# Moving the carry of the first orientation's sum into the middle of the second orientation's accumulation, with held-back sums, an earlier take of y and a split duplication of the step sizes

A Trainium2 kernel in raw Bass, reviewed for correctness before it was run.

## The reference

~~~python
import numpy as np
import jax
import jax.numpy as jnp
def _softmax(x, axis=-1):
    return jax.nn.softmax(x, axis=axis)
def _gelu(x):
    return jax.nn.gelu(x, approximate=True)
def _silu(x):
    return jax.nn.silu(x)
def _sigmoid(x):
    return jax.nn.sigmoid(x)
def _layernorm(x, axis=-1, eps=1e-05):
    m = jnp.mean(x, axis=axis, keepdims=True)
    v = jnp.var(x, axis=axis, keepdims=True)
    return (x - m) / jnp.sqrt(v + eps)
def _scatter_add(tgt, idx, src, axis=0):
    return tgt.at[idx].add(src)
def _segment_sum(src, seg, n):
    return jax.ops.segment_sum(src, seg, n)
kernel_name = 'mk_conv_preact_d2_conv_nhwc768_r2_3e757d'
def setup_inputs(seed: int=0):
    np.random.seed(seed)
    _w = jnp.asarray
    def _rec_inputs():
        import jax
        import jax.numpy as jnp
        _gk = jax.random.key(seed)
        x = -0.0004039 + 1 * jax.random.normal(jax.random.fold_in(_gk, 1), (4, 32, 32, 384), jnp.float32)
        return x
    x = _rec_inputs()
    def _L0_conv_setup():
        import jax, jax.numpy as jnp
        import numpy as np
        B_, H_, W_, DM = (4, 32, 32, 384)
        DI = int(0.5 * DM)
        N = 16
        R = -(-DM // 16)
        K = 4
        def selective_scan(xs, dts, As, Bs, Cs, Dsk):
            u = jnp.moveaxis(xs, -1, 0)
            d = jnp.moveaxis(dts, -1, 0)
            Bt = jnp.moveaxis(Bs, -1, 0)
            Ct = jnp.moveaxis(Cs, -1, 0)
            def step(h, inp):
                u_t, d_t, B_t, C_t = inp
                dA = jnp.exp(d_t[..., None] * As)
                h = h * dA + (d_t * u_t)[..., None] * B_t[:, :, None, :]
                y = jnp.einsum('bkcn,bkn->bkc', h, C_t)
                return (h, y)
            h0 = jnp.zeros(u.shape[1:] + (As.shape[-1],), u.dtype)
            _, ys = jax.lax.scan(step, h0, (u, d, Bt, Ct))
            ys = jnp.moveaxis(ys, 0, -1)
            return ys + Dsk[None, :, :, None] * xs
        key = jax.random.key(seed)
        ks = jax.random.split(key, 8)
        s = lambda i, shape, sc=0.02: jax.random.normal(ks[i], shape, jnp.float32) * sc
        return dict(x=jax.random.normal(ks[0], (B_, H_, W_, DM), jnp.float32), in_proj_w=s(1, (2 * DI, DM)), conv_w=s(2, (DI, 1, 3, 3)), conv_b=jnp.zeros((DI,), jnp.float32), x_proj_w=s(3, (K, R + 2 * N, DI)), dt_projs_w=s(4, (K, DI, R)), dt_projs_b=s(5, (K, DI)), A_logs=jnp.log(jnp.tile(jnp.arange(1, N + 1, dtype=jnp.float32)[None, :], (K * DI, 1))), Ds=jnp.ones((K * DI,), jnp.float32), out_norm_g=jnp.ones((DI,), jnp.float32), out_norm_b=jnp.zeros((DI,), jnp.float32), out_proj_w=s(6, (DM, DI)))
    _L0_conv_all = _L0_conv_setup()
    _L0_conv_in = {k: v for k, v in _L0_conv_all.items() if k in ('in_proj_w', 'conv_w', 'conv_b', 'x_proj_w', 'dt_projs_w', 'dt_projs_b', 'A_logs', 'Ds', 'out_norm_g', 'out_norm_b', 'out_proj_w')}
    del _L0_conv_all
    def _L1_conv_setup():
        import jax, jax.numpy as jnp
        import numpy as np
        B, H, W, C = (32, 32, 32, 384)
        E = 4
        TOPK = 2
        HD = int(C * 0.25)
        key = jax.random.key(seed)
        ks = jax.random.split(key, 7)
        x = jax.random.normal(ks[0], (B, H, W, C), dtype=jnp.float32)
        router_w = jax.random.normal(ks[1], (E, C), dtype=jnp.float32) * 0.02
        router_b = jnp.zeros((E,), dtype=jnp.float32)
        fc1_w = jax.random.normal(ks[2], (E, HD, C), dtype=jnp.float32) * (1.0 / np.sqrt(C))
        fc1_b = jax.random.normal(ks[3], (E, HD), dtype=jnp.float32) * 0.01
        fc2_w = jax.random.normal(ks[4], (E, C, HD), dtype=jnp.float32) * (1.0 / np.sqrt(HD))
        fc2_b = jax.random.normal(ks[5], (E, C), dtype=jnp.float32) * 0.01
        return {'x': x, 'router_w': router_w, 'router_b': router_b, 'fc1_w': fc1_w, 'fc1_b': fc1_b, 'fc2_w': fc2_w, 'fc2_b': fc2_b}
    _L1_conv_all = _L1_conv_setup()
    _L1_conv_in = {k: v for k, v in _L1_conv_all.items() if k in ('router_w', 'router_b', 'fc1_w', 'fc1_b', 'fc2_w', 'fc2_b')}
    del _L1_conv_all
    return {'x': x, 'L0_conv_in_proj_w': _L0_conv_in['in_proj_w'], 'L0_conv_conv_w': _L0_conv_in['conv_w'], 'L0_conv_conv_b': _L0_conv_in['conv_b'], 'L0_conv_x_proj_w': _L0_conv_in['x_proj_w'], 'L0_conv_dt_projs_w': _L0_conv_in['dt_projs_w'], 'L0_conv_dt_projs_b': _L0_conv_in['dt_projs_b'], 'L0_conv_A_logs': _L0_conv_in['A_logs'], 'L0_conv_Ds': _L0_conv_in['Ds'], 'L0_conv_out_norm_g': _L0_conv_in['out_norm_g'], 'L0_conv_out_norm_b': _L0_conv_in['out_norm_b'], 'L0_conv_out_proj_w': _L0_conv_in['out_proj_w'], 'L1_conv_router_w': _L1_conv_in['router_w'], 'L1_conv_router_b': _L1_conv_in['router_b'], 'L1_conv_fc1_w': _L1_conv_in['fc1_w'], 'L1_conv_fc1_b': _L1_conv_in['fc1_b'], 'L1_conv_fc2_w': _L1_conv_in['fc2_w'], 'L1_conv_fc2_b': _L1_conv_in['fc2_b']}
def reference(x, L0_conv_in_proj_w, L0_conv_conv_w, L0_conv_conv_b, L0_conv_x_proj_w, L0_conv_dt_projs_w, L0_conv_dt_projs_b, L0_conv_A_logs, L0_conv_Ds, L0_conv_out_norm_g, L0_conv_out_norm_b, L0_conv_out_proj_w, L1_conv_router_w, L1_conv_router_b, L1_conv_fc1_w, L1_conv_fc1_b, L1_conv_fc2_w, L1_conv_fc2_b):
    import jax
    import jax.numpy as jnp
    def _L0_conv_ref(x, in_proj_w, conv_w, conv_b, x_proj_w, dt_projs_w, dt_projs_b, A_logs, Ds, out_norm_g, out_norm_b, out_proj_w):
        import jax, jax.numpy as jnp
        import numpy as np
        B_, H_, W_, DM = (4, 32, 32, 384)
        DI = int(0.5 * DM)
        N = 16
        R = -(-DM // 16)
        K = 4
        def selective_scan(xs, dts, As, Bs, Cs, Dsk):
            u = jnp.moveaxis(xs, -1, 0)
            d = jnp.moveaxis(dts, -1, 0)
            Bt = jnp.moveaxis(Bs, -1, 0)
            Ct = jnp.moveaxis(Cs, -1, 0)
            def step(h, inp):
                u_t, d_t, B_t, C_t = inp
                dA = jnp.exp(d_t[..., None] * As)
                h = h * dA + (d_t * u_t)[..., None] * B_t[:, :, None, :]
                y = jnp.einsum('bkcn,bkn->bkc', h, C_t)
                return (h, y)
            h0 = jnp.zeros(u.shape[1:] + (As.shape[-1],), u.dtype)
            _, ys = jax.lax.scan(step, h0, (u, d, Bt, Ct))
            ys = jnp.moveaxis(ys, 0, -1)
            return ys + Dsk[None, :, :, None] * xs
        B, H, W, _ = x.shape
        L = H * W
        xz = x @ in_proj_w.T
        xh, z = jnp.split(xz, 2, axis=-1)
        xc = jnp.transpose(xh, (0, 3, 1, 2))
        xc = jax.lax.conv_general_dilated(xc, conv_w, (1, 1), 'SAME', feature_group_count=DI)
        xc = jax.nn.silu(xc + conv_b[None, :, None, None])
        x_flat = xc.reshape(B, DI, L)
        x_t = jnp.transpose(xc, (0, 1, 3, 2)).reshape(B, DI, L)
        x_hwwh = jnp.stack([x_flat, x_t], 1)
        xs = jnp.concatenate([x_hwwh, jnp.flip(x_hwwh, -1)], 1)
        x_dbl = jnp.einsum('bkdl,kcd->bkcl', xs, x_proj_w)
        dts, Bs, Cs = jnp.split(x_dbl, [R, R + N], axis=2)
        dts = jnp.einsum('bkrl,kdr->bkdl', dts, dt_projs_w)
        dts = jax.nn.softplus(dts + dt_projs_b[None, :, :, None])
        As = -jnp.exp(A_logs).reshape(K, DI, N)
        out_y = selective_scan(xs, dts, As, Bs, Cs, Ds.reshape(K, DI))
        inv_y = jnp.flip(out_y[:, 2:4], -1)
        wh_y = jnp.transpose(out_y[:, 1].reshape(B, DI, W, H), (0, 1, 3, 2)).reshape(B, DI, L)
        invwh_y = jnp.transpose(inv_y[:, 1].reshape(B, DI, W, H), (0, 1, 3, 2)).reshape(B, DI, L)
        y = out_y[:, 0] + inv_y[:, 0] + wh_y + invwh_y
        y = jnp.transpose(y, (0, 2, 1)).reshape(B, H, W, DI)
        mu = y.mean(-1, keepdims=True)
        var = y.var(-1, keepdims=True)
        y = (y - mu) / jnp.sqrt(var + 1e-05) * out_norm_g + out_norm_b
        y = y * jax.nn.silu(z)
        return y @ out_proj_w.T
    def _L1_conv_ref(x, router_w, router_b, fc1_w, fc1_b, fc2_w, fc2_b):
        import jax, jax.numpy as jnp
        import numpy as np
        B, H, W, C = (32, 32, 32, 384)
        E = 4
        TOPK = 2
        HD = int(C * 0.25)
        b, h, w, c = x.shape
        xt = x.reshape(b, h * w, c)
        logits = jnp.einsum('bsc,ec->bse', xt, router_w) + router_b
        probs = jax.nn.softmax(logits, axis=-1)
        topk_w, topk_idx = jax.lax.top_k(probs, TOPK)
        topk_w = topk_w / (jnp.sum(topk_w, axis=-1, keepdims=True) + 1e-08)
        combine = jnp.sum(jax.nn.one_hot(topk_idx, E, dtype=xt.dtype) * topk_w[..., None], axis=-2)
        hmid = jax.nn.gelu(jnp.einsum('bsc,ehc->bseh', xt, fc1_w) + fc1_b, approximate=False)
        hw = hmid * combine[..., None]
        out = jnp.einsum('bseh,ech->bsc', hw, fc2_w)
        out = out + jnp.einsum('bse,ec->bsc', combine, fc2_b)
        return out.reshape(b, h, w, c)
    def _gn(v, G=32, eps=1e-05):
        B_, H_, W_, C_ = v.shape
        g = v.reshape(B_, H_, W_, G, C_ // G)
        m = jnp.mean(g, axis=(1, 2, 4), keepdims=True)
        s = jnp.var(g, axis=(1, 2, 4), keepdims=True)
        return ((g - m) / jnp.sqrt(s + eps)).reshape(v.shape)
    def _ln_c(v, eps=1e-06):
        m = jnp.mean(v, axis=-1, keepdims=True)
        s = jnp.var(v, axis=-1, keepdims=True)
        return (v - m) / jnp.sqrt(s + eps)
    def _ln_t(v, eps=1e-05):
        m = jnp.mean(v, axis=-1, keepdims=True)
        s = jnp.var(v, axis=-1, keepdims=True)
        return (v - m) / jnp.sqrt(s + eps)
    def _to_tokens(v):
        B_, H_, W_, C_ = v.shape
        return v.reshape(B_, H_ * W_, C_)
    def _from_tokens(t, like):
        return t.reshape(like.shape)
    x = x + _L0_conv_ref(_gn(x), L0_conv_in_proj_w, L0_conv_conv_w, L0_conv_conv_b, L0_conv_x_proj_w, L0_conv_dt_projs_w, L0_conv_dt_projs_b, L0_conv_A_logs, L0_conv_Ds, L0_conv_out_norm_g, L0_conv_out_norm_b, L0_conv_out_proj_w)
    x = x + _L1_conv_ref(_gn(x), L1_conv_router_w, L1_conv_router_b, L1_conv_fc1_w, L1_conv_fc1_b, L1_conv_fc2_w, L1_conv_fc2_b)
    return x
_drawn_inputs = setup_inputs
def setup_inputs(seed=0):
    import zlib
    import numpy as np
    out = dict(_drawn_inputs(seed))
    spreads = {'L0_conv_conv_b': (0.0, 0.1),
     'L0_conv_Ds': (1.0, 0.6),
     'L0_conv_out_norm_g': (1.0, 0.2),
     'L0_conv_out_norm_b': (0.0, 0.314),
     'L1_conv_router_b': (0.0, 0.1)}
    factors = {'L0_conv_x_proj_w': 64.0,
     'L0_conv_dt_projs_w': 64.0,
     'L0_conv_dt_projs_b': 64.0,
     'L0_conv_A_logs': 64.0,
     'L1_conv_fc1_b': 8.0,
     'L1_conv_fc2_b': 8.0}
    for name, (base, spread) in spreads.items():
        noise = np.random.default_rng([zlib.crc32(name.encode()), seed]).standard_normal(out[name].shape)
        drawn = base * np.exp(spread * noise) if base else spread * noise
        out[name] = jnp.asarray(drawn.astype(out[name].dtype))
    for name, factor in factors.items():
        out[name] = (out[name] * factor).astype(out[name].dtype)
    return out
~~~

## The kernel before

This version passed the check below.

Parts that the change does not touch are left out, as marked.

~~~python
from contextlib import ExitStack
import concourse.bass as bass
from concourse import mybir
F32 = mybir.dt.float32
BF16 = mybir.dt.bfloat16
ALU = mybir.AluOpType
ACT = mybir.ActivationFunctionType
AX_X = mybir.AxisListType.X
P = 128
BATCH = 4
HW = 32
L = HW * HW
C = 384
NC = C // P
GN_GROUPS = 32
DI = 192
HALF = DI - P
N = 16
R = 24
DIRS = 4
KIND = 3
PAIRS = BATCH // 2
TT = L // P
PAD = HW + 2
EXPERTS = 4
HID = 96
BANK = 512
PIECES = 3
PR = 32
KEPT = ("wout", "gam", "bet", "wr", "rb", "b1", "b2", "spread", "eyeb", "wdt", "apar", "dpar", "mask", "ones")
PROJ = 4
UNITS = 4 * BATCH
CG = 3
NP = N // 2
STEPS = NP * CG
BLK = 8
RING = 4
CROWS = 3
TRIPLES = 4
LAG = 7
ROUNDS = 3
AHEAD = 2
LN2 = 0.693147
LOG_MAX = 80.0
Y_STORED = 16 * 3
LAST_U = UNITS - 1
KINDS = (2, 0, 1)
XD = ((0, 2, 1, 3), (0, 1, 2, 3))
def need(eng, semaphore, value):
    if isinstance(value, int) and value <= 0:
        return
    eng.wait_ge(semaphore, value)
def neighbours(chunk):
    assert C // GN_GROUPS <= P
    return [c for c in range(NC) if abs(c - chunk) <= 1]
def halves():
    return [slice(q * BANK, (q + 1) * BANK) for q in range(L // BANK)]
def unit_of(u):
    return u // 4, u // 2 % 2, u % 2
def chunks_of(u):
    order = [("Z", ch) for ch in range(4)] + [("BT", 0)]
    if u % 2 == 0:
        order += [("UT", ch) for ch in range(4)]
    return order + [("DUP", i) for i in range(4)]
CHUNK = {}
for _u in range(UNITS):
    for _what in chunks_of(_u):
        CHUNK[(_u, *_what)] = len(CHUNK)
def chunk_slot(what, i):
    return {"Z": 0, "BT": 4, "UT": 5, "DUP": 16}[what] + i
def u_load(b, what):
    return 3 * b + ("flat", "turned", "skip").index(what)
def by_block(t):
    return t.rearrange("p (j k) -> p k j", k=BLK)
def turned_from(t):
    return t.rearrange("p (j k w) -> p k w j", k=BLK, w=HW)
def turned_to(t):
    return t.rearrange("p (k w j) -> p k w j", k=BLK, w=HW)
def load_rows(sp, d, keep, shared, u):
    b, o, s = unit_of(u)
# ... lines 81 to 83 left out
def load_u(sp, d, keep, shared, b, what):
    part = slice(b % 2 * HALF, (b % 2 + 1) * HALF)
    src = d["u"][b // 2] if what == "skip" else d["ub"][b // 2, ("flat", "turned").index(what)]
    sp.dma_start(keep["u01"][:], src[b % 2]).then_inc(shared["u_in"], 16)
    for lh in range(2):
        dst, rest = keep["u2"][lh * HALF:(lh + 1) * HALF], src[2, part]
        if what == "skip":
            sp.dma_start(dst, rest[:, halves()[lh]]).then_inc(shared["u_in"], 16)
        else:
            sp.dma_start(dst.rearrange("c (k j) -> c k j", k=BLK),
                         rest.rearrange("c (k r j) -> c k r j", k=BLK, r=2)[:, :, lh]).then_inc(shared["u_in"], 16)
def round_cols(r):
    return slice(r * BANK, (r + 1) * BANK)
def tokens(t, blk):
    return t[:, blk * P:(blk + 1) * P]
class Units:
    def __init__(self, nc, ctx, keep, ys, shared):
        def sb(name, shape, dt=F32):
            return ctx.enter_context(nc.sbuf_tensor("m_" + name, shape, dt))
        def sem(name):
            return ctx.enter_context(nc.semaphore("m_" + name))
# ... lines 105 to 108 left out
        self.lnz = flat["y1"][:, 0:ROUNDS * BANK]
        self.dup = (ys["y1"], sb("dup", [P, CG, L]))
        self.wz = flat["y1"][:, ROUNDS * BANK:]
        self.ut = sb("ut", [P, BLK, DI])
        self.dtut = sb("dtut", [P, 2, BLK, DI])
        self.bt = sb("bt", [P, 2, N, BLK])
        self.amin = sb("amin", [P, UNITS // BATCH * STEPS])
        self.aneg = sb("aneg", [P, UNITS // BATCH * STEPS])
        self.dsum = sb("dsum", [P, 2])
        self.dd = keep["area"][:].rearrange("p a l -> p (a l)").rearrange("p (n k j) -> p n k j", n=N, k=BLK)
        self.pm = ctx.enter_context(nc.psum_tensor("m_pm", [P, BANK], F32))
# ... lines 120 to 136 left out
        self.b_row = sem("b_row")
        self.dup_in = [sem(f"dup_in{g}") for g in range(CG)]
    def build_d(self, eng, tt, u, piece):
        eng.wait_ge(self.chunk_taken, CHUNK[u, "BT", 0] + 1)
        need(eng, self.b_row, STEPS * (u - 1) + 6 * (piece + 1) if u else 0)
        rows_n = slice(4 * piece, 4 * piece + 4)
        shape = [P, 4 * BLK, HALF]
        tt(self.dd[:, rows_n].rearrange("p n k j -> p (n k) j"),
           self.bt[:, u % 2, rows_n].rearrange("p n k -> p (n k)").unsqueeze(2).broadcast_to(shape),
           self.keep["mask"][:].unsqueeze(1).broadcast_to(shape), ALU.mult).then_inc(self.d_odd if piece % 2 else self.d_even, 1)
    def double(self, sp, u, groups):
        for g in groups:
            sp.wait_ge(self.chunk_taken, CHUNK[u, "DUP", 1 if g < 2 else 3] + 1)
# ... lines 150 to 152 left out
    def chunk(self, pe, u, what, i):
        b, o, s = unit_of(u)
        pm, rows, u01, u2, eye = self.pm, self.keep["rows"], self.keep["u01"], self.keep["u2"], self.keep["eye"]
        need(pe, self.chunk_taken, CHUNK[u, what, i])
        if what == "Z":
            pe.wait_ge(self.shared["rows_in"], 16 * 2 * (u + 1))
            for x in range(2):
                mm = pe.matmul(pm[:, x * DI:(x + 1) * DI], tokens(rows[0:R + 1], 2 * i + x), self.keep["wdt"][:, o + 2 * s],
                               start=True, stop=True)
        if what == "BT":
            for blk in range(BLK):
                mm = pe.transpose(pm[:, blk * N:(blk + 1) * N], tokens(rows[PR:PR + N], blk), eye[PR:PR + N, PR:PR + N])
        if what == "UT":
            pe.wait_ge(self.shared["u_in"], 16 * 3 * (u_load(b, ("flat", "turned")[o]) + 1))
            for lh in range(2):
                part = slice(lh * HALF, (lh + 1) * HALF)
                for x in range(2):
                    blk = 2 * i + x
                    pe.matmul(pm[part, x * DI + P:(x + 1) * DI], u2[part, blk * HALF:(blk + 1) * HALF], eye[part, part],
                              start=True, stop=True)
                mm = pe.transpose(pm[:, lh * DI:lh * DI + P], tokens(u01[:], 2 * i + lh), eye[:])
        if what == "DUP":
            pe.wait_ge(self.dt_ready, ROUNDS * (u + 1))
            r, chans = i % 2, slice(0, P) if i < 2 else slice(P, DI)
            here = slice(r * HALF, (r + 1) * HALF)
            for blk in range(BLK):
                mm = pe.transpose(pm[0:chans.stop - chans.start, blk::BLK], self.dt_of[here, blk, chans], eye[here, here])
        mm.then_inc(self.chunk_done, 1)
    def take_chunk(self, act, u, what, i):
# ... lines 182 to 195 left out
        if what == "DUP":
            cols = halves()[i % 2]
            if i < 2:
                nc.scalar.copy(self.dup[u % 2][HALF:P, 1, cols], pm[HALF:P])
            dst, src = self.dup[u % 2][0:HALF, 0 if i < 2 else 2, cols], pm[0:HALF]
        nc.scalar.copy(dst, src).then_inc(self.chunk_taken, 1)
    def exponent(self, act, u, part):
        nc, zs, ez = self.nc, self.zs, self.ez
        if part == 0:
            act.wait_ge(self.chunk_taken, CHUNK[u, "Z", 3] + 1)
            nc.scalar.activation(ez, zs, ACT.Abs).then_inc(self.abs_ready, 1)
        if part == 1:
            act.wait_ge(self.abs_ready, u + 1)
            nc.scalar.activation(ez, ez, ACT.Exp, scale=-1.0).then_inc(self.exp_ready, 1)
        if part == 2:
            act.wait_ge(self.exp_ready, u + 1)
            nc.scalar.activation(self.wz, ez, ACT.Identity, bias=1.0).then_inc(self.w_ready, 1)
    def build_rows(self, act, u, piece, lo, hi):
        if lo == 0:
            act.wait_ge(self.chunk_taken, CHUNK[u, "BT", 0] + 1)
            need(act, self.b_row, STEPS * (u - 1) + 6 * (piece + 1) if u else 0)
        for at in range(lo, min(hi, 4 * BLK)):
            n, blk = 4 * piece + at // BLK, at % BLK
            row = self.nc.scalar.activation(self.dd[:, n, blk], self.keep["mask"][:], ACT.Identity,
                                            scale=self.bt[:, u % 2, n, blk:blk + 1])
# ... lines 221 to 228 left out
class Norm:
    def __init__(self, nc, ctx, keep, ys):
        def sb(name, shape):
            return ctx.enter_context(nc.sbuf_tensor("n_" + name, shape, F32))
        def sem(name):
            return ctx.enter_context(nc.semaphore("n_" + name))
# ... lines 235 to 269 left out
    def spread_of(self, dve):
        for t in range(TT):
            for b in range(2):
                last = self.nc.vector.bn_aggr(self.mv[:, t, b], self.st[:, t, b])
        last.then_inc(self.stat_ready, 1)
    def root(self, act, pair):
        act.wait_ge(self.eps_ready, 1)
# ... lines 277 to 283 left out
    def normalise(self, act, pair):
        act.wait_ge(self.shift_ready, pair + 1)
        for t in range(TT):
            for b in range(2):
                last = self.nc.scalar.activation(self.yt[:, t, b], self.yt[:, t, b], ACT.Identity,
                                                 scale=self.scale[:, t, b:b + 1], bias=self.shift[:, t, b:b + 1])
            last.then_inc(self.normal, 1)
    def gate(self, dve, pair, half):
        ts = slice(half * TT // 2, (half + 1) * TT // 2)
# ... lines 293 to 303 left out
def head(nc, d, keep, keep_from, ys, m, shared):
    with ExitStack() as ctx:
        def sb(name, shape, dt=F32):
            return ctx.enter_context(nc.sbuf_tensor("h_" + name, shape, dt))
        def sem(name):
            return ctx.enter_context(nc.semaphore("h_" + name))
# ... lines 310 to 331 left out
        big = [ctx.enter_context(nc.psum_tensor(f"h_big{i}", [P, L], F32)) for i in range(2)]
        pz = [ctx.enter_context(nc.psum_tensor(f"h_pz{i}", [P, BANK], F32)) for i in range(2)]
        pst = ctx.enter_context(nc.psum_tensor("h_pst", [P, BANK], F32))
# ... lines 335 to 359 left out
        U_STORED = 16 * KIND
# ... lines 361 to 436 left out
        def _(pe):
            pe.wait_ge(weights_in["eye"], 16)
            def big_for(*use):
                at = order.index(use)
# ... lines 441 to 550 left out
        def _(act):
# ... lines 552 to 562 left out
            def fill_xpad(pair, kind):
# ... lines 564 to 566 left out
                nc.scalar.copy(xpad[:, kind, 1:HW + 1, 1:HW + 1],
                               big_of("X", pair, kind)[:].rearrange("p (h w) -> p h w", h=HW)).then_inc(xpad_ready, 1)
            def silu_z(pair, tiles):
                for t in tiles:
# ... lines 571 to 587 left out
            def take_xd(pair, at):
# ... lines 589 to 592 left out
                if o:
                    nc.scalar.copy(turned_to(dst[0:3 * PR]), turned_from(src[0:3 * PR]))
                    nc.scalar.copy(dst[3 * PR:P].rearrange("p (w h) -> p w h", w=HW),
                                   src[3 * PR:P, :].rearrange("p (h w) -> p w h", h=HW)).then_inc(xd_taken, 1)
                else:
                    nc.scalar.copy(dst[0:3 * PR].rearrange("p (k j) -> p k j", k=BLK), by_block(src[0:3 * PR]))
# ... lines 599 to 658 left out
        def convolve(eng, pair, kind, taps=range(9)):
            eng.wait_ge(weights_in["conv_p"], 16)
            eng.wait_ge(xpad_ready, pair * KIND + KINDS.index(kind) + 1)
            need(eng, xb_ready, 2 * KIND * (pair - 1) + 2 * KINDS.index(kind) + 2 if pair else 0)
            out = acc[:, kind].rearrange("p (h w) -> p h w", h=HW)
            for tap in taps:
                view = xpad[:, kind, tap // 3:tap // 3 + HW, tap % 3:tap % 3 + HW]
                w = conv_p[:, kind, tap:tap + 1]
                if tap == 0:
# ... lines 668 to 672 left out
        def _(dve):
            chain = ctx.enter_context(nc.semaphore("h_chain"))
# ... lines 675 to 680 left out
            def channel_stats(b):
                for c in range(NC):
                    dve.wait_ge(xt_ready, b * NC + c + 1)
                    for h, q in enumerate(halves()):
                        last = nc.vector.bn_stats(st[:, c, h], xt[b % 2][:, c, q])
                    link(last)
                    last = nc.vector.bn_aggr(mv[:, b, c], st[:, c].rearrange("p a s -> p (a s)"))
                last.then_inc(chan_stats, 1)
            def about_group(b):
                dve.wait_ge(chan_stats, b + 1)
# ... lines 691 to 695 left out
            def normalise(b):
# ... lines 697 to 699 left out
                for c in range(NC):
                    last = nc.vector.tensor_scalar(xn[b % 2][:, c], xt[b % 2][:, c], gmean[:, b, c:c + 1],
                                                   rstd[:, b, c:c + 1], ALU.subtract, ALU.mult)
                last.then_inc(xn_ready, 1)
            channel_stats(0)
            about_group(0)
# ... lines 706 to 739 left out
        def _(pool):
            nc.gpsimd.memset(xpad[:], 0.0).then_inc(borders, 1)
            pool.wait_ge(shared["kept_in"], 16 * len(KEPT))
            pool.wait_ge(turned, NC * BATCH)
            for piece in range(2):
                m.build_d(pool, nc.gpsimd.tensor_tensor, 0, piece)
def scan(nc, d, keep, ys, m, norm, shared):
    with ExitStack() as ctx:
        def sb(name, shape, dt=F32):
            return ctx.enter_context(nc.sbuf_tensor("s_" + name, shape, dt))
        def sem(name):
            return ctx.enter_context(nc.semaphore("s_" + name))
        eye, u01, u2 = (keep[k] for k in ("eye", "u01", "u2"))
        m.wz = sb("wz", [P, ROUNDS * BANK])[:]
        zs, ez, wz, pm, dd, dtut = m.zs, m.ez, m.wz, m.pm, m.dd, m.dtut
        aneg, dsum, dup = m.aneg, m.dsum, m.dup
        a = sb("a", [P, RING, L])
        h = sb("h", [P, TRIPLES * CG, L])
        crow = sb("crow", [P, CROWS, L])
        y01, y2 = ys["y01"], ys["y2"]
        pb = ctx.enter_context(nc.psum_tensor("s_pb", [P, 2, L], F32))
        py = ctx.enter_context(nc.psum_tensor("s_py", [P, L], F32))
        py2 = ctx.enter_context(nc.psum_tensor("s_py2", [P, BANK], F32))
# ... lines 763 to 770 left out
        hc_ready = sem("hc_ready")
        y_added = sem("y_added")
        y_taken = sem("y_taken")
        y_carried = sem("y_carried")
        block = ctx.enter_context(nc.Block())
        LAST = UNITS * STEPS
        U_LOADED = 16 * 3
# ... lines 778 to 782 left out
        def _(sp):
            def load_crow(n):
                u = n // NP
                b, o, s = unit_of(u)
                need(sp, hc_ready, 2 * (n - CROWS + 1))
                for par in range(2):
                    row = d["xd"][b, o, 3 * PR + s * N + 2 * (n % NP) + par]
                    sp.dma_start(crow[par * HALF:(par + 1) * HALF, n % CROWS], row.partition_broadcast(HALF))\
                      .then_inc(crow_in[n % CROWS], 16)
            def store_y(b):
                sp.wait_ge(y_taken, 2 * (taken(b, 1) + 1))
                part = slice(b % 2 * HALF, (b % 2 + 1) * HALF)
                sp.dma_start(d["y"][b // 2, b % 2], y01[:]).then_inc(y_stored[b // 2], 16)
                rows = d["y"][b // 2, 2, part].rearrange("c (h x w) -> x c h w", x=2, w=HW // 2)
                for x in range(2):
                    sp.dma_start(rows[x], y2[x * HALF:(x + 1) * HALF].rearrange("c (h w) -> c h w", w=HW // 2))\
                      .then_inc(y_stored[b // 2], 16)
            for u in range(UNITS):
                b, o, s = unit_of(u)
                for n in range(NP):
                    load_crow(u * NP + n)
                    if n == 0 and u + 1 < UNITS:
                        sp.wait_ge(chunk_done, CHUNK[u, "BT", 0] + 1)
                        load_rows(sp, d, keep, shared, u + 1)
                        if s == 1 and o == 0:
                            sp.wait_ge(chunk_done, CHUNK[u - 1, "UT", 3] + 1)
                            load_u(sp, d, keep, shared, b, "turned")
                        if s == 1 and o == 1:
                            sp.wait_ge(y_taken, 2 * (taken(b, 0) + 1))
                            load_u(sp, d, keep, shared, b + 1, "flat")
                    if n == 3 and s == 0 and o == 0 and u:
                        store_y(b - 1)
                    if n == 0 and u == LAST_U:
                        sp.wait_ge(y_stored[0], 2 * Y_STORED)
                        sp.wait_ge(dtu_ready, UNITS)
                        sp.wait_ge(dt_ready, ROUNDS * UNITS)
                        sp.wait_ge(chunk_done, len(CHUNK))
                        sp.dma_start(ys["y0"][:], d["y"][0].rearrange("t p l -> p t l")).then_inc(norm.y_in, 16)
                    if n == 6 and u == LAST_U:
                        sp.wait_ge(norm.yt_done, TT)
                        sp.dma_start(norm.sz.rearrange("p t b c -> p t (b c)"), d["sz"][0]).then_inc(norm.sz_in, 16)
                    if n == 5 and s == 1 and o == 0:
                        sp.wait_ge(chunk_done, CHUNK[u + 1, "UT", 3] + 1)
                        load_u(sp, d, keep, shared, b, "skip")
                    if n == 7 and u + 1 < UNITS:
                        m.double(sp, u + 1, range(CG))
            store_y(BATCH - 1)
        @block.tensor
        def _(pe):
            def spread_b(u, i):
                n, g = i // CG, i % CG
                step = u * STEPS + i
                if i == 0:
                    pe.wait_ge(dtu_ready, u + 1)
                if i % 6 == 0:
                    piece = i // 6
                    pe.wait_ge(d_odd if piece % 2 else d_even, 2 * u + piece // 2 + 1)
                need(pe, h_ready, step - 1)
                for blk in range(BLK):
                    for r in range(2):
                        here = slice(r * HALF, (r + 1) * HALF)
                        for par in range(2):
                            mm = pe.matmul(pb[par * HALF:(par + 1) * HALF, step % 2, r * BANK + blk:(r + 1) * BANK:BLK],
                                           dtut[here, u % 2, blk, g * HALF:(g + 1) * HALF], dd[here, 2 * n + par, blk],
                                           start=True, stop=True)
                mm.then_inc(b_row, 1)
            def carry(b):
                for x, q in enumerate(halves()):
                    pe.matmul(py[:, q].rearrange("p (w h) -> p w h", h=HW), eye[:],
                              y01[:].rearrange("p (h w) -> p w h", w=HW)[:, x * HW // 2:(x + 1) * HW // 2], start=True, stop=False)
                for apart in range(2):
                    for x in range(2):
                        lh = x ^ apart
                        here, cols = slice(lh * HALF, (lh + 1) * HALF), slice(x * HW // 2, (x + 1) * HW // 2)
                        mm = pe.matmul(py2[x * HALF:(x + 1) * HALF].rearrange("p (w h) -> p w h", h=HW)[:, :, lh * HW // 2:(lh + 1) * HW // 2],
                                       eye[here, here], y2[here].rearrange("p (h w) -> p w h", w=HW)[:, cols], start=(apart == 0), stop=False)
                    mm.then_inc(y_carried, 1)
                    pe.wait_ge(y_carried, 2 * b + apart + 1)
            def add_y(n, part):
                b, o, s = unit_of(n // NP)
                first, last = n % (2 * NP) == 0, n % (2 * NP) == 2 * NP - 1
                if first and part == 0:
                    need(pe, y_taken, 2 * taken(b, o))
                    if o == 1:
                        carry(b)
                at = n % TRIPLES * CG
                pe.wait_ge(hc_ready, 2 * n + (1 if part == 0 else 2))
                need(pe, y_added, CG * n + part)
                for r in range(2):
                    here = slice(r * HALF, (r + 1) * HALF)
                    into = (part + r) % CG
                    opens, closes = first and o == 0 and part == (0, 0, 1)[into], last and part == (2, 1, 2)[into]
                    for x in range(2):
                        if into < 2:
                            dst, src = py[x * HALF:(x + 1) * HALF, halves()[into]], h[here, at + x, halves()[into]]
                        else:
                            dst, src = py2[x * HALF:(x + 1) * HALF], h[here, at + 2, halves()[x]]
                        mm = pe.matmul(dst, eye[here, here], src, start=opens, stop=closes)
                mm.then_inc(y_added, 1)
            for u in range(UNITS):
                for i in range(STEPS):
                    step = u * STEPS + i
                    spread_b(u, i)
                    if step >= LAG:
                        add_y((step - LAG) // CG, (step - LAG) % CG)
                    if u + 1 < UNITS:
                        for what in chunks_of(u + 1):
                            if chunk_slot(*what) == i:
                                m.chunk(pe, u + 1, *what)
                    elif 6 <= i < 6 + TT:
                        t = i - 6
                        if t == 0:
                            pe.wait_ge(norm.y_in, 16)
                            pe.wait_ge(chunk_taken, len(CHUNK))
                        need(pe, norm.yt_taken, t)
                        norm.turn(pe, pm, t)
            for step in range(LAST - LAG, LAST):
                add_y(step // CG, step % CG)
        @block.scalar
        def _(act):
            def logarithm(u, r):
                act.wait_ge(exp_ready, u + 1)
                act.wait_ge(chunk_taken, CHUNK[u, "DUP", 0])
                need(act, dt_ready, ROUNDS * u + r)
                nc.scalar.activation(pm[:], ez[:, round_cols(r)], ACT.Ln, bias=1.0).then_inc(ln_ready, 1)
            def share(k):
                return 4 * BLK * k // 12
            def decay(step):
                u, i = step // STEPS, step % STEPS
                n, g = i // CG, i % CG
                b, o, s = unit_of(u)
                if n == 0:
                    act.wait_ge(dup_in[g], 16 * (u + 1))
                need(act, h_ready, step - RING + 1)
                col = ((o + 2 * s) * CG + g) * NP + n
                nc.scalar.activation(a[:, step % RING], dup[u % 2][:, g], ACT.Exp, scale=aneg[:, col:col + 1]).then_inc(a_ready, 1)
            def take_y(b):
                act.wait_ge(y_added, CG * NP * 4 * (b + 1))
                act.wait_ge(y_carried, 2 * (b + 1))
                nc.scalar.copy(y01[:].rearrange("p (h w) -> p h w", w=HW), py[:].rearrange("p (w h) -> p h w", h=HW)).then_inc(y_taken, 1)
                nc.scalar.copy(y2[:].rearrange("p (h w) -> p h w", w=HW // 2), py2[:].rearrange("p (w h) -> p h w", h=HW)).then_inc(y_taken, 1)
            act.preload_act_table_set("natural_log_exp_and_others")
            for step in range(AHEAD):
                decay(step)
            for u in range(UNITS):
                b, o, s = unit_of(u)
                for i in range(STEPS):
                    step = u * STEPS + i
                    if step + AHEAD < LAST:
                        decay(step + AHEAD)
                    if u + 1 < UNITS:
                        for what in chunks_of(u + 1):
                            if chunk_slot(*what) == i:
                                m.take_chunk(act, u + 1, *what)
                        if 4 <= i < 7:
                            m.exponent(act, u + 1, i - 4)
                        if i in (9, 11, 13):
                            logarithm(u + 1, (i - 9) // 2)
                        if 6 <= i < 18:
                            m.build_rows(act, u + 1, 0, share(i - 6), share(i - 5))
                        if i >= 18:
                            m.build_rows(act, u + 1, 2, share(i - 18), share(i - 17))
                    if i < 6:
                        m.build_rows(act, u, 2, share(i + 6), share(i + 7))
                    if i == 6 and s == 0 and o == 0 and u:
                        take_y(b - 1)
                    if u == LAST_U and 6 <= i < 6 + TT:
                        norm.take(act, pm, 0, i - 6).then_inc(norm.yt_taken, 1)
            norm.root(act, 0)
            norm.normalise(act, 0)
            take_y(BATCH - 1)
        @block.vector
        def _(dve):
            def softplus(u, r, part):
                at = round_cols(r)
                count = ROUNDS * u + r + 1
                if part == 0:
                    dve.wait_ge(w_ready, u + 1)
                    dve.wait_ge(ln_ready, count)
                    nc.vector.scalar_tensor_tensor(pm[:], wz[:, at], -1.0, pm[:], ALU.add, ALU.subtract).then_inc(short_ready, 1)
                if part == 1:
                    dve.wait_ge(short_ready, count)
                    nc.vector.tensor_tensor(pm[:], ez[:, at], pm[:], ALU.subtract).then_inc(log_ready, 1)
                if part == 2:
                    dve.wait_ge(log_ready, count)
                    nc.vector.scalar_tensor_tensor(pm[:], ez[:, at], LN2, pm[:], ALU.mult, ALU.max).then_inc(floor_ready, 1)
                if part == 3:
                    dve.wait_ge(floor_ready, count)
                    nc.vector.scalar_tensor_tensor(zs[:, at], zs[:, at], 0.0, pm[:], ALU.max, ALU.add).then_inc(dt_ready, 1)
            def take_y(b):
                dve.wait_ge(y_added, CG * NP * (4 * b + 2))
                dve.wait_ge(u_in, U_LOADED * (u_load(b, "skip") + 1))
                if b:
                    dve.wait_ge(y_stored[(b - 1) // 2], Y_STORED * ((b - 1) % 2 + 1))
                nc.vector.scalar_tensor_tensor(y01[:], u01[:], dsum[:, 0:1], py[:], ALU.mult, ALU.add).then_inc(y_taken, 1)
                nc.vector.scalar_tensor_tensor(y2[:], u2[:], dsum[:, 1:2], py2[:], ALU.mult, ALU.add).then_inc(y_taken, 1)
            def step_h(step):
                s, n = step // STEPS % 2, step // CG
                dve.wait_ge(b_row, step + 1)
                dve.wait_ge(a_ready, step + 1)
                need(dve, y_added, CG * (n - TRIPLES + 1))
                f = flow(s)
                nc.vector.tensor_tensor_scan(h[:, step % (TRIPLES * CG), f], a[:, step % RING, f], pb[:, step % 2, f], 0.0,
                                             ALU.mult, ALU.add).then_inc(h_ready, 1)
            for u in range(UNITS):
                b, o, s = unit_of(u)
                for i in range(STEPS):
                    step_h(u * STEPS + i)
                    if i == 6 and s == 0 and o == 1:
                        take_y(b)
                    if u + 1 < UNITS:
                        if 9 <= i < 15:
                            softplus(u + 1, (i - 9) // 2, (i - 9) % 2 * 2)
                            softplus(u + 1, (i - 9) // 2, (i - 9) % 2 * 2 + 1)
                        if i == 15:
                            m.times_u(dve, u + 1)
                    if u == LAST_U and i == 0:
                        nc.vector.memset(norm.eps[:], 1e-5).then_inc(norm.eps_ready, 1)
                    if u == LAST_U and 8 <= i < 8 + TT:
                        dve.wait_ge(norm.yt_taken, i - 8 + 1)
                        last = norm.stats(dve, i - 8)
                        if i == 8 + TT - 1:
                            norm.link(dve, last)
                    if u == LAST_U and i == 16:
                        norm.spread_of(dve)
                    if u == LAST_U and i == STEPS - 2:
                        norm.coefficients(dve, 0)
            norm.gate(dve, 0, 0)
        @block.gpsimd
        def _(pool):
            def times_c(n, groups):
                at, c = n % TRIPLES * CG, crow[:, n % CROWS]
                pool.wait_ge(crow_in[n % CROWS], 32 * (n // CROWS + 1))
                pool.wait_ge(h_ready, CG * n + groups.stop)
                here = h[:, at + groups.start:at + groups.stop]
                nc.gpsimd.tensor_tensor(here, here, c.unsqueeze(1).broadcast_to([P, groups.stop - groups.start, L]),
                                        ALU.mult).then_inc(hc_ready, 1)
            for u in range(UNITS):
                for n in range(NP):
                    times_c(u * NP + n, range(0, 2))
                    times_c(u * NP + n, range(2, CG))
                    if n == 1:
                        m.build_d(pool, nc.gpsimd.tensor_tensor, u, 3)
                    if n == 4 and u + 1 < UNITS:
                        m.build_d(pool, nc.gpsimd.tensor_tensor, u + 1, 1)
def tail(nc, d, keep, ys, norm, shared):
    with ExitStack() as ctx:
        def sb(name, shape, dt=F32):
            return ctx.enter_context(nc.sbuf_tensor("t_" + name, shape, dt))
        def sem(name):
            return ctx.enter_context(nc.semaphore("t_" + name))
        eye, gavg, wout, gam, bet, wr, rb, b1, b2, spread, eyeb = (
            keep[k] for k in ("eye", "gavg", "wout", "gam", "bet", "wr", "rb", "b1", "b2", "spread", "eyeb"))
        w1, w2 = sb("w1", [P, NC, C]), sb("w2", [P, NC, C])
        yg = sb("yg", [P, KIND, L])
# ... lines 1038 to 1064 left out
        big = [ctx.enter_context(nc.psum_tensor(f"t_big{i}", [P, L], F32)) for i in range(2)]
        small = [ctx.enter_context(nc.psum_tensor(f"t_small{i}", [P, BANK], F32)) for i in range(3)]
        stat = ctx.enter_context(nc.psum_tensor("t_stat", [P, BANK], F32))
# ... lines 1068 to 1097 left out
        def stage(b):
# ... lines 1099 to 1103 left out
            between = [("STA", 2), ("STA", 3), ("STB", 2), ("STB", 3), ("LG", 1)] if b == 0 else []
            steps += [("LG", b + 1)] if nxt and b else []
            for t in range(TT):
                steps += between[t:t + 1] + [("F2", b, t)]
# ... lines 1108 to 1125 left out
        projected = [(b, c) for b in range(2) for c in range(NC)] + [(b, c) for c in range(NC) for b in range(2, BATCH)]
        sums = [s for s in order if s[0] in ("STA", "STB", "LG")]
        def read(step):
            what, b = step
# ... lines 1130 to 1166 left out
        def _(pe):
# ... lines 1168 to 1263 left out
            for step in order:
# ... lines 1265 to 1269 left out
                if step in sums and sums.index(step):
                    pe.wait_ge(*read(sums[sums.index(step) - 1]))
                work[step[0]](*step[1:])
        @block.scalar
# ... lines 1274 to 1345 left out
        def _(dve):
            chain = ctx.enter_context(nc.semaphore("t_chain"))
# ... lines 1348 to 1352 left out
            V = nc.vector
            def residual(b, c):
# ... lines 1355 to 1363 left out
                if c == NC - 1:
                    last.then_inc(chan_stats, 1)
            def group_means(b):
                dve.wait_ge(chan_stats, b + 1)
# ... lines 1368 to 1373 left out
            def normalise(b):
# ... lines 1375 to 1378 left out
                for c in range(NC):
                    last = V.tensor_scalar(xn[:, b % 2, c], x1[:, b, c], gmean[:, b, c:c + 1], rstd[:, b, c:c + 1], ALU.subtract, ALU.mult)
                last.then_inc(xn_ready, 1)
            def route(b):
                def wide(x):
# ... lines 1384 to 1464 left out
def kept(nc, ctx, d):
    def sb(name, shape, dt=F32):
        return ctx.enter_context(nc.sbuf_tensor("k_" + name, shape, dt))
# ... lines 1468 to 1487 left out
def bass_vision_mamba_moe(nc, x, eye, win, wx, gavg, conv_p, ones, wdt, apar, dpar, mask, wout, ln_g, ln_b, wr, rb, w1, b1, w2, b2, spread, eyeb, out):
    def scratch(name, shape, dt=F32):
        return nc.dram_tensor("scratch_" + name, shape, dt, kind="Internal").ap()
# ... lines 1491 to 1497 left out
    with ExitStack() as ctx:
        keep, keep_from = kept(nc, ctx, d)
        def sem(name):
            return ctx.enter_context(nc.semaphore(name))
# ... lines 1502 to 1506 left out
        def sb(name, shape):
            return ctx.enter_context(nc.sbuf_tensor("y_" + name, shape, F32))
# ... lines 1509 to 1515 left out
def lay_out(np, a):
# ... lines 1517 to 1558 left out
    b2[:, 0:PIECES * EXPERTS] = np.tile(a["L1_conv_fc2_b"], (PIECES, 1))
# ... lines 1560 to 1562 left out
    spread[0:PIECES * EXPERTS] = np.tile(np.arange(EXPERTS)[:, None] == e[None, :], (PIECES, 1))
# ... lines 1564 to 1566 left out
_INS = ["x", "eye", "win", "wx", "gavg", "conv_p", "ones", "wdt", "apar", "dpar", "mask", "wout", "ln_g", "ln_b", "wr", "rb", "w1", "b1", "w2",
        "b2", "spread", "eyeb"]
def kernel(**inputs):
# ... lines 1570 to 1578 left out
    for name in _INS:
        a = _np.ascontiguousarray(laid[name])
        arrays[f"in_{name}_dram"] = a
        args.append(nc.dram_tensor(f"in_{name}_dram", a.shape, _mybir.dt.from_np(a.dtype), kind="ExternalInput").ap())
    args.append(nc.dram_tensor("out_0_dram", (BATCH, HW, HW, C), F32, kind="ExternalOutput").ap())
# ... lines 1584 to 1587 left out
~~~

## The change

The change removes a stall of the tensor engine at the switch between the two scan orientations. Instead of opening the second accumulation with the turned first result, the sums open it themselves, and the first result is added later in six small pieces, one per step. The sums of an even unit after unit 0 start one step later and are caught up one step after that, so the wait for the evacuated sum is hidden. ScalarE takes the finished y earlier in its step, and the step-size rows of the first two channel groups are duplicated one row-pair sooner.

~~~diff
--- before.py
+++ after.py
@@ -37,8 +37,10 @@
 RING = 4
 CROWS = 3
 TRIPLES = 4
 LAG = 7
+CAUGHT_UP = 9
+CARRIED = 6
 ROUNDS = 3
 AHEAD = 2
 LN2 = 0.693147
 LOG_MAX = 80.0
@@ -823,10 +825,12 @@
                         sp.dma_start(norm.sz.rearrange("p t b c -> p t (b c)"), d["sz"][0]).then_inc(norm.sz_in, 16)
                     if n == 5 and s == 1 and o == 0:
                         sp.wait_ge(chunk_done, CHUNK[u + 1, "UT", 3] + 1)
                         load_u(sp, d, keep, shared, b, "skip")
+                    if n == 6 and u + 1 < UNITS:
+                        m.double(sp, u + 1, range(2))
                     if n == 7 and u + 1 < UNITS:
-                        m.double(sp, u + 1, range(CG))
+                        m.double(sp, u + 1, range(2, CG))
             store_y(BATCH - 1)
         @block.tensor
         def _(pe):
             def spread_b(u, i):
@@ -845,47 +849,61 @@
                             mm = pe.matmul(pb[par * HALF:(par + 1) * HALF, step % 2, r * BANK + blk:(r + 1) * BANK:BLK],
                                            dtut[here, u % 2, blk, g * HALF:(g + 1) * HALF], dd[here, 2 * n + par, blk],
                                            start=True, stop=True)
                 mm.then_inc(b_row, 1)
-            def carry(b):
-                for x, q in enumerate(halves()):
-                    pe.matmul(py[:, q].rearrange("p (w h) -> p w h", h=HW), eye[:],
-                              y01[:].rearrange("p (h w) -> p w h", w=HW)[:, x * HW // 2:(x + 1) * HW // 2], start=True, stop=False)
-                for apart in range(2):
+            def carry(b, piece):
+                first = CG * NP * 4 * b + CG * NP * 2
+                pe.wait_ge(y_added, first + CAUGHT_UP + 1 + piece - LAG)
+                if piece < 4:
+                    q, w = halves()[piece // 2], piece % 2
+                    mm = pe.matmul(py[:, q].rearrange("p (w h) -> p w h", h=HW)[:, w * HW // 4:(w + 1) * HW // 4], eye[:],
+                                   y01[:].rearrange("p (h w) -> p w h", w=HW)[:, piece * HW // 4:(piece + 1) * HW // 4],
+                                   start=False, stop=False)
+                else:
                     for x in range(2):
-                        lh = x ^ apart
+                        lh = x ^ (piece - 4)
                         here, cols = slice(lh * HALF, (lh + 1) * HALF), slice(x * HW // 2, (x + 1) * HW // 2)
                         mm = pe.matmul(py2[x * HALF:(x + 1) * HALF].rearrange("p (w h) -> p w h", h=HW)[:, :, lh * HW // 2:(lh + 1) * HW // 2],
-                                       eye[here, here], y2[here].rearrange("p (h w) -> p w h", w=HW)[:, cols], start=(apart == 0), stop=False)
-                    mm.then_inc(y_carried, 1)
-                    pe.wait_ge(y_carried, 2 * b + apart + 1)
+                                       eye[here, here], y2[here].rearrange("p (h w) -> p w h", w=HW)[:, cols], start=False, stop=False)
+                mm.then_inc(y_carried, 1)
+                pe.wait_ge(y_carried, CARRIED * b + piece + 1)
             def add_y(n, part):
                 b, o, s = unit_of(n // NP)
                 first, last = n % (2 * NP) == 0, n % (2 * NP) == 2 * NP - 1
                 if first and part == 0:
                     need(pe, y_taken, 2 * taken(b, o))
-                    if o == 1:
-                        carry(b)
                 at = n % TRIPLES * CG
                 pe.wait_ge(hc_ready, 2 * n + (1 if part == 0 else 2))
                 need(pe, y_added, CG * n + part)
                 for r in range(2):
                     here = slice(r * HALF, (r + 1) * HALF)
                     into = (part + r) % CG
-                    opens, closes = first and o == 0 and part == (0, 0, 1)[into], last and part == (2, 1, 2)[into]
+                    opens, closes = first and part == (0, 0, 1)[into], last and part == (2, 1, 2)[into]
                     for x in range(2):
                         if into < 2:
                             dst, src = py[x * HALF:(x + 1) * HALF, halves()[into]], h[here, at + x, halves()[into]]
                         else:
                             dst, src = py2[x * HALF:(x + 1) * HALF], h[here, at + 2, halves()[x]]
                         mm = pe.matmul(dst, eye[here, here], src, start=opens, stop=closes)
                 mm.then_inc(y_added, 1)
+            def sums(u, i):
+                at = u * STEPS + i - LAG
+                held = u > 0 and u % 2 == 0
+                if at < 0 or held and i == LAG:
+                    return []
+                if held and LAG < i < CAUGHT_UP:
+                    return [at - 1]
+                if held and i == CAUGHT_UP:
+                    return [at - 1, at]
+                return [at]
             for u in range(UNITS):
                 for i in range(STEPS):
                     step = u * STEPS + i
                     spread_b(u, i)
-                    if step >= LAG:
-                        add_y((step - LAG) // CG, (step - LAG) % CG)
+                    for summed in sums(u, i):
+                        add_y(summed // CG, summed % CG)
+                    if u % 4 == 2 and CAUGHT_UP < i <= CAUGHT_UP + CARRIED:
+                        carry(u // 4, i - CAUGHT_UP - 1)
                     if u + 1 < UNITS:
                         for what in chunks_of(u + 1):
                             if chunk_slot(*what) == i:
                                 m.chunk(pe, u + 1, *what)
@@ -917,9 +935,9 @@
                 col = ((o + 2 * s) * CG + g) * NP + n
                 nc.scalar.activation(a[:, step % RING], dup[u % 2][:, g], ACT.Exp, scale=aneg[:, col:col + 1]).then_inc(a_ready, 1)
             def take_y(b):
                 act.wait_ge(y_added, CG * NP * 4 * (b + 1))
-                act.wait_ge(y_carried, 2 * (b + 1))
+                act.wait_ge(y_carried, CARRIED * (b + 1))
                 nc.scalar.copy(y01[:].rearrange("p (h w) -> p h w", w=HW), py[:].rearrange("p (w h) -> p h w", h=HW)).then_inc(y_taken, 1)
                 nc.scalar.copy(y2[:].rearrange("p (h w) -> p h w", w=HW // 2), py2[:].rearrange("p (w h) -> p h w", h=HW)).then_inc(y_taken, 1)
             act.preload_act_table_set("natural_log_exp_and_others")
             for step in range(AHEAD):
@@ -929,8 +947,10 @@
                 for i in range(STEPS):
                     step = u * STEPS + i
                     if step + AHEAD < LAST:
                         decay(step + AHEAD)
+                    if i == 6 and s == 0 and o == 0 and u:
+                        take_y(b - 1)
                     if u + 1 < UNITS:
                         for what in chunks_of(u + 1):
                             if chunk_slot(*what) == i:
                                 m.take_chunk(act, u + 1, *what)
@@ -943,10 +963,8 @@
                         if i >= 18:
                             m.build_rows(act, u + 1, 2, share(i - 18), share(i - 17))
                     if i < 6:
                         m.build_rows(act, u, 2, share(i + 6), share(i + 7))
-                    if i == 6 and s == 0 and o == 0 and u:
-                        take_y(b - 1)
                     if u == LAST_U and 6 <= i < 6 + TT:
                         norm.take(act, pm, 0, i - 6).then_inc(norm.yt_taken, 1)
             norm.root(act, 0)
             norm.normalise(act, 0)
~~~

## The check

The check is the build for the chip, then a run in the instruction-level simulator with its race detector on. The run must end, and the outputs must be finite and agree with the reference within bounds. The ways it can end:

A. it passes
B. a data race: two accesses to the same memory (SBUF, PSUM or DRAM) that nothing orders, a PSUM bank conflict among them
C. a semaphore race: a wait that different increments can meet, or an increment or clear that is not ordered with a wait and can change what the wait sees
D. deadlock or hang: instructions wait on each other for ever, whether the build finds the cycle, the simulator stops, or the run times out
E. NaN or inf turns up in an output or on the way
F. wrong values: finite, but they differ from the reference by more than the check allows
G. a read of memory that was never written or still holds another tile's data, or an access out of bounds
H. the build refuses the kernel: no space, an operand or instruction that the hardware rules do not allow, or a check of the builder such as low-precision accumulation
I. the chip stops the program with an error

## The review, before the run

**Order of sums.** With `LAG = 7`, a held unit adds nothing at i=7, index 24u at i=8, and 24u+1 and 24u+2 at i=9. Every index is issued once and in order. The trailing loop `range(LAST - LAG, LAST)` is unchanged.

**Opening flags.** `opens` now fires for both orientations. The two `py` banks open in part 0 and `py2` opens in part 1, over all columns and both partition halves. Index +2 is issued before the first carry at i=10, so `start=False` lands on set bits. `closes` still names the last part that touches each bank.

**Layout of the carry.** Piece p < 4 writes columns q*512 + w*256, which is w-index 8p. It reads `piece * HW // 4`, also 8p. Pieces 4 and 5 equal the old `apart` 0 and 1.

**y01 and y2.** DVE writes them, and `need(pe, y_taken, 2 * taken(b, o))` in the first add precedes the carry in PE order. ScalarE overwrites them only after `y_carried >= CARRIED * (b + 1)`, which equals six increments per batch.

**Deadlock.** ScalarE's `take_y` at i=6 needs add 24u-1, which PE issues at i=6. That add needs earlier scans, whose decays were issued AHEAD, and GpSimd's products of them. DVE at i=12 needs `y_added` 24u+3, reached at PE i=9. The early `double` call for groups 0 and 1 waits for DUP 1 at i=17, and that chunk does not depend on row 8u+7, which SP loads afterwards. No cycle found.

**Split duplication.** Groups 0 and 1 already waited only for DUP 1, and each group has its own `dup_in`. Safe.

**Carry against the add issued just before it.** This place deserves the least trust. At i = 10+piece, PE first issues add index first+3+piece and then calls `carry`, which waits with `pe.wait_ge(y_added, first + CAUGHT_UP + 1 + piece - LAG)`. That value is first+3+piece. The add just issued raises the semaphore to first+4+piece when it completes.

`add_y` itself already waited for first+3+piece through `need(pe, y_added, CG * n + part)`. The carry's wait therefore adds nothing and leaves the latest add uncovered.

The bank overlaps are as follows.
- Piece 0 follows part 0, which writes bank 0. Piece 0 writes bank 0 with all 128 rows.
- Pieces 1 and 2 follow parts 1 and 2 and touch no bank those adds wrote.
- Piece 3 follows part 0, whose r=1 writes bank 1. Piece 3 writes bank 1 with all rows.
- Piece 4 follows part 1, whose r=1 writes `py2[0:64]` from rows 64–127. Piece 4 at x=0 writes `py2[0:64]` from rows 0–63.
- Piece 5 follows part 2, whose r=0 writes `py2[0:64]` from rows 0–63. Piece 5 at x=0 writes it from rows 64–127.

Pieces 0 and 3 share row groups with the add, and chunk UT already mixes half-row and full-row writes into one bank without a wait. Those two may count as ordered.

Pieces 4 and 5 do not share the row tile. The Trainium skill's PSUM page says different row tiles must not write one bank and quadrant at the same time, and that software must order them. The addresses overlap as well, and both matmuls accumulate.

The older code guards exactly this pattern: each `add_y` waits for the one before, and the old `carry` waited on `y_carried` after each `apart`. The carry's wait would have to be one higher. The remaining hope is that the detector treats all PE writes as ordered, but the self-waits in the version that passed argue against it.

**After the carry.** `pe.wait_ge(y_carried, CARRIED * b + piece + 1)` orders the next add. Safe.

**Numerics.** Only the order of fp32 addition changes.

Chances: A 25, B 66, C 2, D 3, E 0.5, F 2, G 0.5, H 0.5, I 0.5.
Forecast: B

## The result

The version failed with a data race.

~~~text
PsumBankConflict: PSUM bank conflict (core 0): PE WRITE(s_py2) and the earlier PE WRITE(s_py2) both use PSUM bank 7, partitions 0-31, and nothing orders them: the earlier instruction is PE instruction #2779 and engine PE is only synchronized with PE instructions through #2744. PSUM collision: two Tensor Engine matmuls from different row tiles (stationary operands at SBUF partitions 64 and 0, tiling mode 64x64) write the same PSUM bank quadrant (partitions 0-63 and 0-63) without ordering. The PE array runs different row tiles of one tiling mode concurrently; on trn2 this is NRT error 1004 (PSUM_COLLISION) at 4 or more fp32 columns per matmul and silently wrong sums at 1-2 columns. Order the two with a semaphore wait, or put them on different banks. (neuron-cc's scheduler fences such pairs, in a pass concourse does not run; Tile serializes the accesses to each PSUM bank.)
Prior Instruction I-4428 :  PE Matmult out=[dt.float32@s_py2_set:[[512, 64], [1, 512]]] in=[dt.float32@s_h_set+794624:[[12288, 64], [1, 512]], dt.float32@k_eye_set+8256:[[128, 64], [1, 64]]] start_tensor_calc=False stop_tensor_calc=False tile_size=(64, 64) tile_position=(64, 0) 
Current Instruction I-4431 :  PE Matmult wait:S[s_y_added]>=55 out=[dt.float32@s_py2_set:[[512, 64], [32, 16], [1, 16]]] in=[dt.float32@y_y2_set:[[512, 64], [1, 16], [32, 16]], dt.float32@k_eye_set:[[128, 64], [1, 64]]] start_tensor_calc=False stop_tensor_calc=False tile_size=(64, 64) tile_position=(0, 0) 
~~~

## The repair

A later version passed the same check. Against the failing version:

~~~diff
--- before.py
+++ after.py
@@ -846,19 +846,19 @@
                     for r in range(2):
                         here = slice(r * HALF, (r + 1) * HALF)
                         for par in range(2):
                             mm = pe.matmul(pb[par * HALF:(par + 1) * HALF, step % 2, r * BANK + blk:(r + 1) * BANK:BLK],
                                            dtut[here, u % 2, blk, g * HALF:(g + 1) * HALF], dd[here, 2 * n + par, blk],
                                            start=True, stop=True)
                 mm.then_inc(b_row, 1)
             def carry(b, piece):
                 first = CG * NP * 4 * b + CG * NP * 2
-                pe.wait_ge(y_added, first + CAUGHT_UP + 1 + piece - LAG)
+                pe.wait_ge(y_added, first + CAUGHT_UP + 2 + piece - LAG)
                 if piece < 4:
                     q, w = halves()[piece // 2], piece % 2
                     mm = pe.matmul(py[:, q].rearrange("p (w h) -> p w h", h=HW)[:, w * HW // 4:(w + 1) * HW // 4], eye[:],
                                    y01[:].rearrange("p (h w) -> p w h", w=HW)[:, piece * HW // 4:(piece + 1) * HW // 4],
                                    start=False, stop=False)
                 else:
                     for x in range(2):
                         lh = x ^ (piece - 4)
                         here, cols = slice(lh * HALF, (lh + 1) * HALF), slice(x * HW // 2, (x + 1) * HW // 2)
~~~

## Why

The fault is the threshold of the first wait in `carry`: `pe.wait_ge(y_added, first + CAUGHT_UP + 1 + piece - LAG)`. It is one too low to cover the add issued just before the carry.

**The arithmetic.** The message shows `wait:S[s_y_added]>=55`. For b = 0, `first` is 3·8·4·0 + 3·8·2 = 48, so the wait is 48 + 9 + 1 + piece − 7 = 51 + piece. The value 55 means piece 4. The loop calls `carry(u // 4, i - CAUGHT_UP - 1)`, so this is u = 2, i = 14, step 62.

In the same trip `sums(2, 14)` returns index 62 − 7 = 55, and `add_y(18, 1)` runs before the carry. That add has already waited for `need(pe, y_added, CG * n + part)`, which is 3·18 + 1 = 55. Its own increment, from 55 to 56, comes with its last matmul. The carry's wait for 55 was therefore already satisfied and orders nothing new.

**The two writers.** In part 1 with r = 1, `into` is 2. The matmul with x = 0 reads `h[64:128, at + 2]` and writes `py2[0:64]`. Here `at` is 18 % 4 · 3 = 6, so the slot is 8. The prior instruction's offset 794624 is 64·12288 + 8·1024, which is that operand, at tile position (64, 0).

Piece 4 with x = 0 has `lh = 0`. It reads `y2` from partitions 0–63 and writes `py2[0:64]` at tile position (0, 0). These are different row tiles on the same quadrants of bank 7.

**The instruction numbers agree.** Counting only matmuls, #2744 fits the matmul of piece 3, which PE waited for through `y_carried`. The 32 matmuls of `spread_b` and three of the add then reach #2779, the prior instruction. No chunk falls between them, because the slots are 0 to 8 and 16 to 19.

**The other pieces.** Pieces 0 to 3 come earlier in PE order and raised no report. Pieces 0 and 3 do share a bank with the add before them, but they use all 128 rows and so a different tiling mode, which the message's rule does not name. By the code, piece 5 has the same fault as piece 4. It follows part 2, whose r = 0, x = 0 matmul writes `py2[0:64]` from rows 0–63, and it writes there from rows 64–127. The run stopped before reaching it.

**The repair.** It is one changed line, with `+ 2` in place of `+ 1`. The wait becomes first + 4 + piece, or 56 for the reported case, which only the add just issued can reach. The increment sits on that add's last matmul, and the Trainium skill's TensorE page states that matmuls complete in program order. All four matmuls of the add are therefore finished before the carry writes. The same holds for piece 5 and for every batch.

This is a cure and does not merely silence the check: the missing edge now exists. It cannot hang, because the awaited increment belongs to an instruction earlier in PE's own stream.

The catch-up in `sums`, the new `opens`, the earlier `take_y` and the split `double` are the same in the failing and the passing version. They needed no change.

**Not settled.** The cost of the added wait is not shown. Neither is whether the failing version would have produced wrong numbers, since it was stopped before any comparison.

## On a chip

It could do harm on a chip: the Trainium skill's PSUM page reports, as measured, that two TensorE writes from different row tiles of one tiling mode into one bank and quadrant raise error 1004 at four or more fp32 columns, and these matmuls write 512 and 256. Whether these two would overlap in time on silicon was not run.

## The review in hindsight

The forecast was right. The deciding step was setting three values side by side: the carry waits for first+3+piece, the add before it had already waited for the same number, and that add completes only at first+4+piece. From there "The carry's wait therefore adds nothing and leaves the latest add uncovered" follows.

Listing bank and row tile piece by piece then separated the overlaps that raised no report from those of pieces 4 and 5. The message names piece 4 with x = 0, as the review described it. Leaving pieces 0 and 3 as probably ordered also agrees with the run, which passed over both before stopping.

The review also named the cure, "The carry's wait would have to be one higher", which is the repair. The hope it left open, that the detector treats all PE writes as ordered, was closed by the tool.

## What to carry to other kernels

When a matmul joins an accumulation that other matmuls are filling, compare its wait with the count the previous writer's own increment produces, not with the count that writer waited for. On the same engine and semaphore, a wait equal to the predecessor's own wait orders nothing new. Program order on the tensor engine does not protect two matmuls from different row tiles of one tiling mode on one PSUM bank and quadrant. List bank, partitions and stationary start row for each pair that no wait yet orders whenever accumulating matmuls are interleaved in a new order.
